# A change to a kernel

A Trainium2 kernel in Tile for eight cores. Each change is traced through the code before it is run; then its result is given, and at the end why.

## The inputs

From the reference program:

~~~python
kernel_name = 'mk_decoder_preln_d1_seqx_r4_ddf99a'
~~~

The reference program's inputs, by name, type and shape, before any split over the cores:

~~~text
x: bfloat16 [16, 256, 256]
ctx_1024: bfloat16 [16, 256, 256]
L0_attn_w_qkv: bfloat16 [256, 768]
L0_attn_w_out: bfloat16 [256, 256]
L0_xattn_igate_kernel: bfloat16 [768, 4]
L0_xattn_igate_bias: bfloat16 [4]
L0_xattn_fgate_kernel: bfloat16 [768, 4]
L0_xattn_fgate_bias: bfloat16 [4]
L0_xattn_outnorm_scale: bfloat16 [256]
L0_ffn_centroids: bfloat16 [16, 256]
L0_ffn_expert_biases: bfloat16 [16]
L0_ffn_Wr: bfloat16 [16, 256, 256]
L0_ffn_br: bfloat16 [16, 256]
L0_ffn_Ws: bfloat16 [2, 256, 256]
L0_ffn_bs: bfloat16 [2, 256]
~~~

## The kernel

This version passes the check below. Parts that the changes do not touch are left out, as marked.

~~~python
import ml_dtypes
import numpy as np
import concourse.bass as bass
import concourse.tile as tile
from concourse import mybir
F32 = mybir.dt.float32
BF16 = mybir.dt.bfloat16
ALU = mybir.AluOpType
ACT = mybir.ActivationFunctionType
AX = mybir.AxisListType
P = 128
BIG = 1.0e30
WARM_S = 0
def input_shard_spec():
    core = ("core_a", "core_b", "hbm")
    return {
        "x": (core, None, None),
        "ctx_1024": (core, None, None),
        "L0_ffn_Wr": (core, None, None),
    }
def _tables():
    inv = (1.0 / np.float32(10000.0) ** (np.arange(0, 16, 2, dtype=np.float32) / np.float32(16))).astype(np.float32)
    freqs = np.outer(np.arange(256, dtype=np.float32), inv).astype(np.float32)
    ct = np.repeat(np.cos(freqs), 2, axis=1)
    st = np.repeat(np.sin(freqs), 2, axis=1)
    st[:, 0::2] *= -1.0
    cs = np.tile(np.concatenate([ct.T, st.T], axis=0), (4, 1))
    i = np.arange(128)
# ... lines 29 to 42 left out
def kernel(tc, ins, outs):
# ... lines 44 to 51 left out
    V, S, G, T = nc.vector, nc.scalar, nc.gpsimd, nc.tensor
# ... lines 53 to 57 left out
    with tc.sbuf_pool(name="cst", bufs=1) as C, tc.sbuf_pool(name="wk", bufs=2) as WP, tc.psum_pool(name="ps", bufs=4) as PS:
        fixed = {}
        def view(ap, shape):
            n = int(np.prod(shape[1:]))
            ap = ap[0 : shape[0], 0:n]
            if len(shape) == 3:
                ap = ap.rearrange("p (a f) -> p a f", a=shape[1])
            if len(shape) == 4:
                ap = ap.rearrange("p (a b f) -> p a b f", a=shape[1], b=shape[2])
            return ap
        class W:
            @staticmethod
            def tile(shape, dt, name, tag, bufs=2):
                if fixed:
                    name, tag, bufs = name + "_f", tag + "_f", min(bufs, 2)
                return WP.tile(shape, dt, name=name, tag=tag, bufs=bufs)
        class FB:
            @staticmethod
            def tile(shape, dt, name, tag, bufs):
                return view(fixed[name], shape)
        def tr_tile(shape, dt=BF16):
            if fixed:
                return view(fixed["tr"], shape)
            return PS.tile(shape, dt, name="tr", tag="g", bufs=4)
        def mm_tile(shape, name="mm"):
            if fixed:
                return view(fixed[name], shape)
            return PS.tile(shape, F32, name=name, tag="g", bufs=4)
        with tc.block(schedule_with_timeline_sim=True):
            x_sb = C.tile([P, 4, 256], BF16, name="x_sb")
            xv = x.rearrange("b (t p) d -> p (b t) d", p=P)
            nc.sync.dma_start(out=x_sb[:, 0:2, :], in_=xv[:, 0:2, :])
            wq_sb = C.tile([P, 2, 768], BF16, name="wq_sb")
            nc.scalar.dma_start(out=wq_sb[:], in_=wqkv.rearrange("(c p) n -> p c n", p=P))
            ca = C.tile([P, 256], BF16, name="ca")
            nc.sync.dma_start(out=ca[:], in_=d_ca[:])
            S.preload_act_table_set("natural_log_exp_and_others")
            cst = C.tile([P, 256], F32, name="cst")
            nc.sync.dma_start(out=cst[:], in_=d_cs[:])
            nc.sync.dma_start(out=x_sb[:, 2:4, :], in_=xv[:, 2:4, :])
            wr_sb = C.tile([P, 2, 2, 256], BF16, name="wr_sb")
            nc.sync.dma_start(out=wr_sb[:], in_=Wr.rearrange("e (c p) d -> p e c d", p=P))
            ctx_sb = C.tile([P, 4, 256], BF16, name="ctx_sb")
            nc.sync.dma_start(out=ctx_sb[:], in_=ctx.rearrange("b (t p) d -> p (b t) d", p=P))
            cb = C.tile([P, 900], BF16, name="cb")
            nc.sync.dma_start(out=cb[:], in_=d_cb[:])
            wo_sb = C.tile([P, 2, 256], BF16, name="wo_sb")
            nc.sync.dma_start(out=wo_sb[:], in_=wout.rearrange("(c p) n -> p c n", p=P))
            nid4 = C.tile([4, 4], F32, name="nid4")
            nc.sync.dma_start(out=nid4[:], in_=d_nid[:])
            wg_sb = C.tile([P, 6, 2, 4], BF16, name="wg_sb")
            nc.sync.dma_start(out=wg_sb[:, :, 0, :], in_=wfg.rearrange("(c p) n -> p c n", p=P))
            nc.sync.dma_start(out=wg_sb[:, :, 1, :], in_=wig.rearrange("(c p) n -> p c n", p=P))
            gbrow = C.tile([1, 8], BF16, name="gbrow")
            nc.sync.dma_start(out=gbrow[:, 0:4], in_=bfg.rearrange("(o h) -> o h", o=1))
            nc.sync.dma_start(out=gbrow[:, 4:8], in_=big_.rearrange("(o h) -> o h", o=1))
            osc_row = C.tile([1, 256], BF16, name="osc_row")
            nc.sync.dma_start(out=osc_row[:], in_=osc.rearrange("(o d) -> o d", o=1))
            ws_sb = C.tile([P, 2, 2, 256], BF16, name="ws_sb")
            nc.sync.dma_start(out=ws_sb[:], in_=Ws.rearrange("e (c p) d -> p e c d", p=P))
            cen_sb = C.tile([16, 256], BF16, name="cen_sb")
            nc.sync.dma_start(out=cen_sb[:], in_=cen[:, :])
            eb_sb = C.tile([1, 16], BF16, name="eb_sb")
            nc.sync.dma_start(out=eb_sb[:], in_=eb.rearrange("(o e) -> o e", o=1))
            brs = C.tile([P, 256], BF16, name="brs")
# ... lines 123 to 130 left out
            eps = C.tile([P, 1], F32, name="eps")
            V.memset(eps[:], 1e-5)
            one_c = C.tile([P, 1], F32, name="one_c")
            V.memset(one_c[:], 1.0)
            ones_row = C.tile([1, 256], BF16, name="ones_row")
            G.memset(ones_row[:], 1.0)
            onesf = C.tile([4, 256], F32, name="onesf")
            G.memset(onesf[:], 1.0)
            vaug = C.tile([P, 2, 4, 2, 4, 17], BF16, name="vaug")
            G.memset(vaug[:].rearrange("p b g i h d -> p (b g i h) d")[:, :, 16:17], 1.0)
            vc = C.tile([P, 4, 4, 64], BF16, name="vc")
            ones_col = C.tile([P, 1], BF16, name="ones_col")
            V.memset(ones_col[:], 1.0)
            mrs = []
            for b in range(2):
                mr = C.tile([P, 256], BF16, name=f"mr{b}")
                G.memset(mr[:].bitcast(F32), 0.0)
                mrs.append(mr)
            gb2 = C.tile([1, 2, 8], BF16, name="gb2")
            junk = C.tile([P, 512], BF16, name="junk")
            V.memset(junk[:].bitcast(F32), 0.0)
            def warm(n, cols=512):
                pw = mm_tile([P, 512])
                for _ in range(n):
                    T.matmul(pw[:, 0:cols], lhsT=junk[:, 0:128], rhs=junk[:, 0:cols], start=True, stop=True)
            g4s = []
            for t in range(4):
                g4 = C.tile([P, 128], BF16, name=f"g4{t}")
# ... lines 159 to 162 left out
            for t in range(4):
                m = C.tile([P, 8], F32, name=f"m2f{t}")
                G.memset(m[:], 3.0e38)
                m2f.append(m)
            def rstd_of(src_tiles, n, tag):
                mv = W.tile([P, n, 2], F32, name=f"mv{tag}", tag=f"mv{tag}")
                sts = []
                for s in src_tiles:
                    st = W.tile([P, 6], F32, name="bnst", tag="bnst", bufs=4)
                    V.bn_stats(out=st[:], in_=s)
                    sts.append(st)
                for i, st in enumerate(sts):
                    V.bn_aggr(out=mv[:, i, :], in_=st[:])
                ln = W.tile([P, n], F32, name=f"ln{tag}", tag=f"ln{tag}")
                S.activation(out=ln[:], in_=mv[:, :, 1], func=ACT.Ln, bias=eps[:])
                rs = W.tile([P, n], F32, name=f"rs{tag}", tag=f"rs{tag}")
                S.activation(out=rs[:], in_=ln[:], func=ACT.Exp, scale=-0.5)
                return mv, rs
            wrt_my = C.tile([P, 2, 2, 256], BF16, name="wrt_my")
            wrt = C.tile([P, 8, 1024], BF16, name="wrt")
            def wprep(e):
                pt = tr_tile([P, 2, 256])
                for dc in range(2):
                    for oc in range(2):
                        T.transpose(pt[:, dc, oc * 128 : oc * 128 + 128], wr_sb[:, e, oc, dc * 128 : dc * 128 + 128], ident)
                V.tensor_copy(out=wrt_my[:, e, :, :], in_=pt[:])
                if e == 0:
                    return
                with tc.collective(replica_groups=[list(range(8))], shared_outs=[wrt[:]], sems=1) as cc:
                    (recv,) = cc.sems
                    inc = cc.remote_dma_broadcast_einops(
                        wrt[:], wrt_my[:].rearrange("p e c o -> p (e c o)"), remote_sem=recv, repeat="R p f -> S p R f"
                    )
                    cc.wait_inc(recv, inc, acquire=[wrt[:]])
            wpad = C.tile([P, 2, 32, 32], BF16, name="wpad")
            wqh = wq_sb[:, :, 0:512].rearrange("p c (h d) -> p c h d", d=16)
            def pad_weights(hs, copy):
                copy(out=wpad[:, :, hs, 0:16], in_=wqh[:, :, hs, :])
                for r in range(2):
                    copy(out=wpad[:, :, hs, 16 + r : 32 : 2], in_=wqh[:, :, hs, 1 - r : 16 : 2])
            xnT = C.tile([P, 2, 512], BF16, name="xnT")
            kT = C.tile([P, 2, 4, 256], BF16, name="kT")
            qT1 = C.tile([P, 2, 4, 256], BF16, name="qT1")
            x1 = C.tile([P, 4, 256], F32, name="x1")
            x2 = C.tile([P, 4, 256], F32, name="x2")
            oscb = C.tile([P, 256], BF16, name="oscb")
            ebb = C.tile([P, 16], BF16, name="ebb")
            ctxT = C.tile([P, 2, 512], BF16, name="ctxT")
            wsT = C.tile([P, 2, 256], BF16, name="wsT")
            cenT = C.tile([P, 2, 16], BF16, name="cenT")
            wg8 = C.tile([P, 4, 8], BF16, name="wg8")
            def front_stats(b):
                return rstd_of([x_sb[:, t, :] for t in (2 * b, 2 * b + 1)], 2, "a")
            def normed(src, b, mv_rs):
                mv, rs = mv_rs
                xns = []
                for i in range(2):
                    xn = W.tile([P, 256], BF16, name="xn", tag="xn", bufs=4)
                    V.tensor_scalar(out=xn[:], in0=src[:, 2 * b + i, :], scalar1=mv[:, i, 0:1], scalar2=rs[:, i : i + 1], op0=ALU.subtract, op1=ALU.mult)
                    xns.append(xn)
                return xns
            def front_tr(b, xns, copy):
                pt = tr_tile([P, 2, 256])
                for i in range(2):
                    for c in range(2):
                        T.transpose(pt[:, c, i * 128 : i * 128 + 128], xns[i][:, c * 128 : c * 128 + 128], ident)
                copy(out=xnT[:, :, b * 256 : b * 256 + 256], in_=pt[:])
            qcss = [C.tile([P, 4, 256], BF16, name=f"qcs{b}") for b in range(2)]
            def front_qk(b, g2, side):
                csb = cst[:].unsqueeze(1).to_broadcast([P, 2, 256])
                gs = slice(2 * g2, 2 * g2 + 2)
                hb, dst = ((0, qcss[b][:, gs, :]), (16, kT[:, b, gs, :]))[side]
                pp = mm_tile([P, 2, 256])
                for k in range(2):
                    h0 = hb + 8 * g2 + 4 * k
                    for c in range(2):
                        T.matmul(
                            pp[:, k, :],
                            lhsT=wpad[:, c, h0 : h0 + 4, :].rearrange("p h d -> p (h d)"),
                            rhs=xnT[:, c, b * 256 : b * 256 + 256],
                            start=c == 0,
                            stop=c == 1,
                        )
                V.tensor_tensor(out=dst, in0=pp[:], in1=csb, op=ALU.mult)
            def front_perm(b, g2, copy):
                pr = mm_tile([P, 2, 256])
                for k in range(2):
                    T.matmul(pr[:, k, :], lhsT=perm, rhs=qcss[b][:, 2 * g2 + k, :], start=True, stop=True)
                copy(out=qT1[:, b, 2 * g2 : 2 * g2 + 2, :], in_=pr[:])
            def front_v(b):
                pv = mm_tile([P, 2, 256])
                for i in range(2):
                    t = 2 * b + i
                    for c in range(2):
                        T.matmul(pv[:, i, :], lhsT=xnT[:, c, t * 128 : t * 128 + 128], rhs=wq_sb[:, c, 512:768], start=c == 0, stop=c == 1)
                for i in range(2):
                    S.copy(out=vaug[:, b, :, i, :, 0:16], in_=pv[:, i, :].rearrange("p (g h d) -> p g h d", g=4, h=4))
            def scores(PA, b, s_):
                g, jp = divmod(s_, 2)
                ps = PA.tile([P, 2, 512], F32, name="sc", tag="sc", bufs=2)
                for jj in range(WARM_S):
                    T.matmul(ps[:, jj, 384:512], lhsT=junk[:, 0:128], rhs=junk[:, 0:128], start=True, stop=True)
                for jj in range(2):
                    j = 2 * jp + jj
                    r = slice(32 * j, 32 * j + 32)
                    T.matmul(ps[:, jj, 0:256], lhsT=kT[r, b, g, 0:128], rhs=qT1[r, b, g, :], start=True, stop=True)
                    T.matmul(ps[:, jj, 256:384], lhsT=kT[r, b, g, 128:256], rhs=qT1[r, b, g, 128:256], start=True, stop=True)
                return ps
            def probs(ps):
                pT = W.tile([P, 2, 512], BF16, name="pT", tag="pT", bufs=4)
                S.activation(out=pT[:, :, 0:384], in_=ps[:, :, 0:384], func=ACT.Exp, scale=0.25)
                dg = pT[:].rearrange("p j (a m) -> p j a m", a=2)[:, :, :, 0:128]
                G.affine_select(out=dg, in_=dg, pattern=[[0, 2], [0, 2], [1, 128]], compare_op=ALU.is_ge, fill=0.0, base=0, channel_multiplier=-1)
                return pT
            ria = C.tile([P, 2, 2, 16], F32, name="ria")
            on = C.tile([P, 2, 2, 2, 2, 64], BF16, name="on")
# ... lines 279 to 301 left out
            def out_tr(b, i, copy):
                pt = tr_tile([P, 2, 128])
                for c in range(2):
                    T.transpose(pt[:, c, :], on[:, b, c, i].rearrange("p g f -> p (g f)"), ident)
                oTs[b, i] = W.tile([P, 2, 128], BF16, name="oT", tag="oT", bufs=4)
                copy(out=oTs[b, i][:], in_=pt[:])
            def out_proj(b, i):
                t = 2 * b + i
                pa = mm_tile([P, 256])
                for c in range(2):
                    T.matmul(pa[:], lhsT=oTs[b, i][:, c, :], rhs=wo_sb[:, c, :], start=c == 0, stop=c == 1)
                V.tensor_tensor(out=x1[:, t, :], in0=pa[:], in1=x_sb[:, t, :], op=ALU.add)
            def redo(b):
                kf = kT[:].rearrange("p b g t -> p (b g t)")
                qf = qT1[:].rearrange("p b g t -> p (b g t)")
                vf = vaug[:].rearrange("p b g i h d -> p (b g i h d)")
                onr = W.tile([P, 2, 2, 2, 64], BF16, name="onr", tag="onr", bufs=1)
                of = onr[:].rearrange("p c g i f -> p (c g i f)")
                with tc.For_i(0, 4, 1) as ig:
                    qc = W.tile([P, 256], BF16, name="qc", tag="qc", bufs=1)
                    V.tensor_copy(out=qc[:], in_=qf[:, bass.ds(ig * 256 + b * 1024, 256)])
                    kc = W.tile([P, 256], BF16, name="kc", tag="kc", bufs=1)
                    V.tensor_copy(out=kc[:], in_=kf[:, bass.ds(ig * 256 + b * 1024, 256)])
                    va = W.tile([P, 2, 4, 17], BF16, name="va", tag="va", bufs=1)
                    V.tensor_copy(out=va[:].rearrange("p i h d -> p (i h d)"), in_=vf[:, bass.ds(ig * 136 + b * 544, 136)])
                    bk = mm_tile([P, 512])
                    oacc = bk[:, 256:392].rearrange("p (i h d) -> p i h d", i=2, h=4)
                    for h in range(4):
                        r = slice(32 * h, 32 * h + 32)
                        sn = W.tile([P, 512], F32, name="sn", tag="sn", bufs=1)
                        T.matmul(bk[:, 0:128], lhsT=qc[r, 0:128], rhs=kc[r, 0:128], start=True, stop=True)
                        V.tensor_copy(out=sn[:, 0:128], in_=bk[:, 0:128])
                        T.matmul(bk[:, 0:256], lhsT=qc[r, 128:256], rhs=kc[r, :], start=True, stop=True)
                        V.tensor_copy(out=sn[:, 128:384], in_=bk[:, 0:256])
                        dg = sn[:].rearrange("p (a m) -> p a m", a=2)[:, :, 0:128]
                        G.affine_select(out=dg, in_=dg, pattern=[[0, 2], [-1, 128]], compare_op=ALU.is_ge, fill=-BIG, base=0, channel_multiplier=1)
                        nm = W.tile([P, 2], F32, name="nmr", tag="nmr", bufs=1)
                        V.tensor_reduce(out=nm[:, 0:1], in_=sn[:, 0:128], axis=AX.X, op=ALU.max, negate=True)
                        V.tensor_reduce(out=nm[:, 1:2], in_=sn[:, 128:384], axis=AX.X, op=ALU.max, negate=True)
                        V.tensor_scalar(out=nm[:], in0=nm[:], scalar1=0.25, scalar2=None, op0=ALU.mult)
                        pb = W.tile([P, 384], BF16, name="pb", tag="pb", bufs=1)
                        S.activation(out=pb[:, 0:128], in_=sn[:, 0:128], func=ACT.Exp, scale=0.25, bias=nm[:, 0:1])
                        S.activation(out=pb[:, 128:384], in_=sn[:, 128:384], func=ACT.Exp, scale=0.25, bias=nm[:, 1:2])
                        pt = tr_tile([P, 384])
                        for k in range(3):
                            T.transpose(pt[:, 128 * k : 128 * k + 128], pb[:, 128 * k : 128 * k + 128], ident)
                        pT = W.tile([P, 384], BF16, name="pTr", tag="pTr", bufs=1)
                        V.tensor_copy(out=pT[:], in_=pt[:])
                        v0, v1 = va[:, 0, h, :], va[:, 1, h, :]
                        T.matmul(oacc[:, 0, h, :], lhsT=pT[:, 0:128], rhs=v0, start=True, stop=True)
                        T.matmul(oacc[:, 1, h, :], lhsT=pT[:, 128:256], rhs=v0, start=True, stop=False)
                        T.matmul(oacc[:, 1, h, :], lhsT=pT[:, 256:384], rhs=v1, start=False, stop=True)
                    ov = oacc.rearrange("p i h d -> p (i h) d")
                    ri = W.tile([P, 8], F32, name="rir", tag="rir", bufs=1)
                    V.reciprocal(out=ri[:], in_=ov[:, :, 16])
                    V.tensor_tensor(
                        out=of[:, bass.ds(ig * 128, 128)].rearrange("p (h d) -> p h d", d=16),
                        in0=ov[:, :, 0:16],
                        in1=ri[:].unsqueeze(2).to_broadcast([P, 8, 16]),
                        op=ALU.mult,
                    )
                for c in range(2):
                    V.tensor_copy(out=on[:, b, c], in_=onr[:, c].rearrange("p g i f -> p i g f"))
                for i in range(2):
                    out_tr(b, i, V.tensor_copy)
                    out_proj(b, i)
                mlstm_tr(b, normed(x1, b, mlstm_stats(b)))
            def redo_if_unsafe(PB, fl, cms):
                flag = nc.values_load(fl[0:1, 0:1], skip_runtime_bounds_check_because="the flag is a comparison result, 0 or 1")
                fast = {k: gt[k, 1] for k in ("at", "et")}
                kept_gt, kept_cvs = dict(gt), dict(cvs)
                with tc.If(flag != 0, preferred_fallthrough_block=False):
                    hs = [PB.tile([P, 512], F32, name=f"fb{k}", tag="h", bufs=4) for k in range(3)]
                    mm = PS.tile([P, 512], F32, name="mm", tag="g", bufs=4)
                    tr = PS.tile([P, 512], BF16, name="tr", tag="g", bufs=4)
                    fixed.update(mm=mm, tr=tr, pf=hs[0], pk=hs[0], pd=hs[0], prow=hs[1], cv=hs[1], pcs=hs[2])
                    for b in range(2):
                        redo(b)
                        gates_ctx(FB, b)
                        gates_q(b)
                        gates_cs(b)
                        gates_e(b)
                        for h in range(4):
                            qk_raw(FB, b, h, V.tensor_copy)
                        for h in range(4):
                            cm = decay(FB, b, h)
                            if b == 0:
                                values(b, h, cm)
                            else:
                                V.tensor_copy(out=cms[b, h][:], in_=cm[:])
                        if b == 0:
                            mlstm_out(b)
                        else:
                            for k, dst in fast.items():
                                V.tensor_copy(out=dst[:], in_=gt[k, b][:])
                    fixed.clear()
                gt.update(kept_gt)
                cvs.update(kept_cvs)
            def unsafe_flag():
                mx = W.tile([P, 2], BF16, name="mx", tag="mx")
                rr = ria[:].rearrange("p b c h -> p (b c h)")
                V.tensor_reduce(out=mx[:, 0:1], in_=rr, axis=AX.X, op=ALU.max)
                V.tensor_reduce(out=mx[:, 1:2], in_=rr, axis=AX.X, op=ALU.min)
                pm = tr_tile([1, 2, 128])
                for k in range(2):
                    T.transpose(pm[:, k, :], mx[:, k : k + 1], ident)
                m2 = W.tile([1, 2], F32, name="m2", tag="m2")
                V.tensor_reduce(out=m2[:, 0:1], in_=pm[:, 0, :], axis=AX.X, op=ALU.max)
                V.tensor_reduce(out=m2[:, 1:2], in_=pm[:, 1, :], axis=AX.X, op=ALU.min)
                lo = W.tile([1, 1], F32, name="lo", tag="lo")
                V.tensor_scalar(out=lo[:], in0=m2[:, 1:2], scalar1=1e-25, scalar2=None, op0=ALU.is_lt)
                fl = W.tile([1, 1], mybir.dt.int32, name="fl", tag="fl")
                V.scalar_tensor_tensor(out=fl[:], in0=m2[:, 0:1], scalar=1e15, in1=lo[:], op0=ALU.is_gt, op1=ALU.max)
                return fl
            def prep_ctxT(b):
                pt = tr_tile([P, 2, 256])
                for i in range(2):
                    for c in range(2):
                        T.transpose(pt[:, c, i * 128 : i * 128 + 128], ctx_sb[:, 2 * b + i, c * 128 : c * 128 + 128], ident)
                V.tensor_copy(out=ctxT[:, :, b * 256 : b * 256 + 256], in_=pt[:])
            def prep_vc(b, copy):
                pv = mm_tile([P, 2, 256])
                for i in range(2):
                    for c in range(2):
                        tk = slice((2 * b + i) * 128, (2 * b + i) * 128 + 128)
                        T.matmul(pv[:, i, c * 128 : c * 128 + 128], lhsT=ctxT[:, c, tk], rhs=cenb, start=True, stop=True)
                copy(out=vc[:, 2 * b : 2 * b + 2, :, :], in_=pv[:].rearrange("p i (h d) -> p i h d", d=64))
            def prep_gw():
                wgv = wg_sb[:].rearrange("p c g h -> p c (g h)")
                G.tensor_scalar(out=wg8[:, 0:2], in0=wgv[:, 0:2], scalar1=8.0, scalar2=None, op0=ALU.mult)
                G.tensor_tensor(out=wg8[:, 2:4], in0=wgv[:, 2:4], in1=wgv[:, 4:6], op=ALU.add)
                G.tensor_copy(out=gb2[:], in_=gbrow[:].unsqueeze(1).to_broadcast([1, 2, 8]))
                G.tensor_tensor(out=wsm[:], in0=ws_sb[:, 0], in1=ws_sb[:, 1], op=ALU.add)
            wsm = C.tile([P, 2, 256], BF16, name="wsm")
            def prep_b():
                po = mm_tile([P, 272])
                T.matmul(po[:, 0:256], lhsT=ones_row[:, 0:128], rhs=osc_row[:], start=True, stop=True)
                T.matmul(po[:, 256:272], lhsT=ones_row[:, 0:128], rhs=eb_sb[:], start=True, stop=True)
                V.tensor_copy(out=oscb[:], in_=po[:, 0:256])
                V.tensor_copy(out=ebb[:], in_=po[:, 256:272])
                pt = tr_tile([P, 2, 256])
                for dc in range(2):
                    for oc in range(2):
                        T.transpose(pt[:, dc, oc * 128 : oc * 128 + 128], wsm[:, oc, dc * 128 : dc * 128 + 128], ident)
                V.tensor_scalar(out=wsT[:], in0=pt[:], scalar1=0.5, scalar2=None, op0=ALU.mult)
                pt = tr_tile([P, 2, 16])
                for c in range(2):
                    T.transpose(pt[:, c, :], cen_sb[:, c * 128 : c * 128 + 128], ident[0:16, 0:16])
                V.tensor_copy(out=cenT[:], in_=pt[:])
            qTs = [C.tile([P, 2, 256], BF16, name=f"mq{b}") for b in range(2)]
            def mlstm_stats(b):
                return rstd_of([x1[:, t, :] for t in (2 * b, 2 * b + 1)], 2, "b")
            def mlstm_tr(b, xns, dve=False):
                pt = tr_tile([P, 2, 256])
                for i in range(2):
                    for c in range(2):
                        T.transpose(pt[:, c, i * 128 : i * 128 + 128], xns[i][:, c * 128 : c * 128 + 128], ident)
                if dve:
                    V.tensor_scalar(out=qTs[b][:], in0=pt[:], scalar1=0.125, scalar2=None, op0=ALU.mult)
                else:
                    S.mul(out=qTs[b][:], in_=pt[:], mul=0.125)
            gt = {}
            def gates_ctx(PB, b):
                o = b * 256
                pf = PB.tile([P, 2, 8], F32, name="pf", tag="h", bufs=4)
                prow = PB.tile([4, 256], F32, name="prow", tag="h", bufs=4)
                T.matmul(pf[:].rearrange("p i k -> p (i k)"), lhsT=ones_row[:, 0:128], rhs=gb2[:].rearrange("p i k -> p (i k)"), start=True, stop=False, skip_group_check=True)
                for i in range(2):
                    for c in range(2):
                        T.matmul(pf[:, i, :], lhsT=ctxT[:, c, o + i * 128 : o + i * 128 + 128], rhs=wg8[:, 2 + c, :], start=False, stop=False, skip_group_check=True)
                T.matmul(prow[:], lhsT=gbrow[:, 4:8], rhs=ones_row[:], start=True, stop=False, skip_group_check=True)
                for c in range(2):
                    T.matmul(prow[:], lhsT=wg8[:, 2 + c, 4:8], rhs=ctxT[:, c, o : o + 256], start=False, stop=False, skip_group_check=True)
                gt["pf", b], gt["prow", b] = pf, prow
            def gates_q(b):
                pf, prow = gt["pf", b], gt["prow", b]
                qT = qTs[b]
                for i in range(2):
                    for c in range(2):
                        T.matmul(pf[:, i, :], lhsT=qT[:, c, i * 128 : i * 128 + 128], rhs=wg8[:, c, :], start=False, stop=c == 1, skip_group_check=True)
                for c in range(2):
                    T.matmul(prow[:], lhsT=wg8[:, c, 4:8], rhs=qT[:, c, :], start=False, stop=False, skip_group_check=True)
                lf = W.tile([P, 2, 4], F32, name="lf", tag="lf")
                ex = W.tile([P, 2, 4], F32, name="ex", tag="ex")
                fp = pf[:, :, 0:4]
                S.activation(out=ex[:], in_=fp, func=ACT.Abs)
                S.activation(out=ex[:], in_=ex[:], func=ACT.Exp, scale=-1.0)
                S.activation(out=ex[:], in_=ex[:], func=ACT.Ln, bias=one_c[:])
                V.scalar_tensor_tensor(out=lf[:], in0=fp, scalar=0.0, in1=ex[:], op0=ALU.min, op1=ALU.subtract)
                lfh = W.tile([P, 2, 4], BF16, name="lfh", tag="lfh")
                lfl = W.tile([P, 2, 4], BF16, name="lfl", tag="lfl")
                V.tensor_copy(out=lfh[:], in_=lf[:])
                V.tensor_tensor(out=lfl[:], in0=lf[:], in1=lfh[:], op=ALU.subtract)
                ai = W.tile([P, 2, 4], F32, name="ai", tag="ai")
                V.tensor_copy(out=ai[:], in_=pf[:, :, 4:8])
                gt["lf", b], gt["ai", b] = (lfh, lfl), ai
            def gates_cs(b):
                prow, lfs = gt["prow", b], gt["lf", b]
                mr = mrs[b]
                for tl in lfs:
                    T.matmul(prow[:], lhsT=tl[:, 0, :], rhs=ntri2, start=False, stop=False, skip_group_check=True)
                    T.matmul(prow[:, 128:256], lhsT=tl[:, 1, :], rhs=ntri, start=False, stop=tl is lfs[1], skip_group_check=True)
                M = W.tile([4, 256], F32, name="M", tag="M")
                V.tensor_tensor_scan(out=M[:], data0=onesf[:], data1=prow[:], initial=-3.0e38, op0=ALU.mult, op1=ALU.max)
                V.tensor_scalar(out=mr[0:4], in0=M[:], scalar1=-1.0, scalar2=None, op0=ALU.mult)
                V.scalar_tensor_tensor(out=mr[32:36], in0=M[:], scalar=-1.0, in1=mr[0:4], op0=ALU.mult, op1=ALU.subtract)
                pcs = mm_tile([P, 3, 2, 4], "pcs")
                def cs_mm(dst, i, last):
                    todo = [(ntri, 0)] if i == 0 else [(nones, 0), (ntri, 1)]
                    todo = [(w, tl[:, ii, :]) for tl in lfs for w, ii in todo]
                    for k, (w, rhs) in enumerate(todo):
                        T.matmul(dst, lhsT=w, rhs=rhs, start=k == 0, stop=last and k == len(todo) - 1, skip_group_check=True)
                for i in range(2):
                    cs_mm(pcs[:, 0, i, :], i, True)
                at = W.tile([P, 2, 4], F32, name="at", tag="at")
                V.tensor_tensor(out=at[:], in0=gt["ai", b][:], in1=pcs[:, 0], op=ALU.add)
                gt["pcs", b], gt["at", b], gt["M", b] = pcs, at, M
                gt["cs_mm", b] = cs_mm
            def gates_e(b):
                pcs, M = gt["pcs", b], gt["M", b]
                for i in range(2):
                    gt["cs_mm", b](pcs[:, 1, i, :], i, False)
                    T.matmul(pcs[:, 1, i, :], lhsT=M[:, i * 128 : i * 128 + 128], rhs=nid4[:], start=False, stop=True, skip_group_check=True)
                et = W.tile([P, 2, 4], F32, name="et", tag="et")
                S.activation(out=et[:], in_=pcs[:, 1], func=ACT.Exp)
                gt["et", b] = et
            cvs = {}
            qks = C.tile([P, 8, 384], BF16, name="qks")
            def qk_raw(PB, b, h, copy):
                o = b * 256
                qT = qTs[b]
                r = slice(64 * (h % 2), 64 * (h % 2) + 64)
                hp = h // 2
                pk = PB.tile([P, 384], F32, name="pk", tag="h", bufs=4)
                T.matmul(pk[:, 0:256], lhsT=ctxT[r, hp, o : o + 128], rhs=qT[r, hp, :], start=True, stop=True)
                T.matmul(pk[:, 256:384], lhsT=ctxT[r, hp, o + 128 : o + 256], rhs=qT[r, hp, 128:256], start=True, stop=True)
                copy(out=qks[:, 4 * b + h, :], in_=pk[:])
            def decay(PB, b, h):
                hb = 4 * b + h
                at, mr = gt["at", b], mrs[b]
                pd = PB.tile([P, 384], F32, name="pd", tag="h", bufs=4)
                T.matmul(pd[:, 0:256], lhsT=hcol[:, h : h + 1].to_broadcast([P, 128]), rhs=mr[:], start=True, stop=True)
                T.matmul(pd[:, 256:384], lhsT=hcol[:, h : h + 1].to_broadcast([P, 128]), rhs=mr[:, 128:256], start=True, stop=True)
                D = W.tile([P, 512], BF16, name="D", tag="D", bufs=4)
                S.activation(out=D[:, 0:256], in_=pd[:, 0:256], func=ACT.Exp, bias=at[:, 0, h : h + 1])
                S.activation(out=D[:, 256:384], in_=pd[:, 256:384], func=ACT.Exp, bias=at[:, 1, h : h + 1])
                dg = D[:].rearrange("p (a m) -> p a m", a=2)[:, :, 0:128]
                G.affine_select(out=dg, in_=dg, pattern=[[0, 2], [1, 128]], compare_op=ALU.is_ge, fill=0.0, base=0, channel_multiplier=-1)
                cm = W.tile([P, 384], BF16, name="cm", tag="cm", bufs=4)
                V.tensor_tensor(out=cm[:], in0=qks[:, hb, :], in1=D[:, 0:384], op=ALU.mult)
                return cm
            def values(b, h, cm):
                t0, t1_ = 2 * b, 2 * b + 1
                if h == 0:
                    cvs[b] = mm_tile([P, 2, 4, 64], "cv")
                cv = cvs[b]
                dn = gt["pcs", b][:, 2]
                T.matmul(cv[:, 0, h, :], lhsT=cm[:, 0:128], rhs=vc[:, t0, h, :], start=True, stop=True)
                T.matmul(dn[:, 0, h : h + 1], lhsT=cm[:, 0:128], rhs=ones_col[:], start=True, stop=True)
                T.matmul(cv[:, 1, h, :], lhsT=cm[:, 128:256], rhs=vc[:, t0, h, :], start=True, stop=False)
                T.matmul(cv[:, 1, h, :], lhsT=cm[:, 256:384], rhs=vc[:, t1_, h, :], start=False, stop=True)
                T.matmul(dn[:, 1, h : h + 1], lhsT=cm[:, 128:256], rhs=ones_col[:], start=True, stop=False)
                T.matmul(dn[:, 1, h : h + 1], lhsT=cm[:, 256:384], rhs=ones_col[:], start=False, stop=True)
            def mlstm_out(b):
                Ts = (2 * b, 2 * b + 1)
                cv = cvs[b]
                et = gt["et", b]
                dn = gt["pcs", b][:, 2]
                sq = W.tile([P, 2, 4, 64], F32, name="sq", tag="sq")
                ss = W.tile([P, 2, 4], F32, name="ss", tag="ss")
                for i in range(2):
                    S.activation(out=sq[:, i], in_=cv[:, i], func=ACT.Square)
                den = W.tile([P, 2, 4], F32, name="den", tag="den")
                V.scalar_tensor_tensor(out=den[:], in0=dn, scalar=-1.0, in1=et[:], op0=ALU.mult, op1=ALU.max)
                V.tensor_tensor(out=den[:], in0=den[:], in1=dn, op=ALU.max)
                V.tensor_scalar(out=den[:], in0=den[:], scalar1=1e-6, scalar2=None, op0=ALU.add)
                r = W.tile([P, 2, 4], F32, name="r", tag="r")
                V.reciprocal(out=r[:], in_=den[:])
                for i in range(2):
                    V.tensor_reduce(out=ss[:, i], in_=sq[:, i], axis=AX.X, op=ALU.add)
                V.tensor_tensor(out=ss[:], in0=ss[:], in1=r[:], op=ALU.mult)
                V.tensor_tensor(out=ss[:], in0=ss[:], in1=r[:], op=ALU.mult)
                S.activation(out=ss[:], in_=ss[:], func=ACT.Ln, scale=1.0 / 64, bias=eps[:])
                S.activation(out=ss[:], in_=ss[:], func=ACT.Exp, scale=-0.5)
                V.tensor_tensor(out=r[:], in0=r[:], in1=ss[:], op=ALU.mult)
                nm = W.tile([P, 2, 4, 64], BF16, name="nm", tag="nm")
                for i, t in enumerate(Ts):
                    V.tensor_tensor(out=nm[:, i], in0=cv[:, i], in1=r[:, i].unsqueeze(2).to_broadcast([P, 4, 64]), op=ALU.mult)
                    nv = nm[:, i].rearrange("p h d -> p (h d)")
                    V.tensor_tensor(out=nv, in0=nv, in1=oscb[:], op=ALU.mult)
                    V.tensor_tensor(out=x2[:, t, :], in0=nv, in1=x1[:, t, :], op=ALU.add)
            osb = C.tile([P, 4, 256], BF16, name="osb")
            oall = C.tile([P, 4, 8, 256], BF16, name="oall")
            ms = {}
            def moe_u(t):
                mv, rs = rstd_of([x2[:, t, :]], 1, "c")
                ub = W.tile([P, 256], BF16, name="ub", tag="ub")
                V.tensor_scalar(out=ub[:], in0=x2[:, t, :], scalar1=mv[:, 0, 0:1], scalar2=rs[:], op0=ALU.subtract, op1=ALU.mult)
                s1 = W.tile([P, 2], F32, name="s1", tag="s1")
                G.tensor_scalar(out=s1[:, 0:1], in0=rs[:], scalar1=1.0, scalar2=None, op0=ALU.add)
                G.tensor_tensor(out=s1[:, 1:2], in0=rs[:], in1=mv[:, 0, 0:1], op=ALU.mult)
                xu = W.tile([P, 256], F32, name="xu", tag="xu", bufs=4)
                G.tensor_scalar(out=xu[:], in0=x2[:, t, :], scalar1=s1[:, 0:1], scalar2=s1[:, 1:2], op0=ALU.mult, op1=ALU.subtract)
                pt = tr_tile([P, 2, 128])
                for c in range(2):
                    T.transpose(pt[:, c, :], ub[:, c * 128 : c * 128 + 128], ident)
                uT = W.tile([P, 2, 128], BF16, name="uT", tag="uT", bufs=4)
                S.copy(out=uT[:], in_=pt[:])
                ms[t] = [uT, xu]
            def moe_route(t):
# ... lines 612 to 616 left out
                sc = W.tile([P, 16], F32, name="scr", tag="scr")
                V.tensor_tensor(out=sc[:], in0=pr[:], in1=ebb[:], op=ALU.add)
                m8 = W.tile([P, 8], F32, name="m8", tag="m8")
                V.max(out=m8[:], in_=sc[:])
                nmx = W.tile([P, 1], F32, name="nmx", tag="nmx")
                V.tensor_scalar(out=nmx[:], in0=m8[:, 0:1], scalar1=-1.0, scalar2=None, op0=ALU.mult)
                e = W.tile([P, 16], F32, name="e", tag="e")
                es = W.tile([P, 1], F32, name="es", tag="es")
                S.activation(out=e[:], in_=sc[:], func=ACT.Exp, bias=nmx[:], accum_out=es[:])
                V.tensor_copy(out=m2f[t][:, 0:2], in_=m8[:, 0:2])
                rep = W.tile([P, 16], F32, name="rep", tag="rep")
# ... lines 628 to 631 left out
            def moe_gT(t):
                pg = tr_tile([P, 128])
                T.transpose(pg[:], g4s[t][:], ident)
                gT = W.tile([P, 128], BF16, name="gT", tag="gT", bufs=4)
                V.tensor_copy(out=gT[:], in_=pg[:])
                ms[t] += [gT, None, {}]
            def moe_base(PM, t):
                uT, gT = ms[t][0], ms[t][2]
                po = ms[t][3] = PM.tile([P, 256], F32, name="po", tag="po", bufs=2)
                for c in range(2):
                    T.matmul(po[:], lhsT=uT[:, c, :], rhs=wsT[:, c, :], start=c == 0, stop=False)
                T.matmul(po[:], lhsT=gT[:], rhs=brs[:], start=False, stop=False)
            def moe_gu(PM, t, k):
                uT, gT = ms[t][0], ms[t][2]
                pb = PM.tile([P, 4, 128], F32, name="pb", tag="pb", bufs=2)
# ... lines 647 to 649 left out
                gbc = W.tile([P, 4, 128], BF16, name="gbc", tag="gbc", bufs=4)
                S.copy(out=gbc[:], in_=pb[:])
                gu = W.tile([P, 4, 2, 128], BF16, name="gu", tag="gu", bufs=8)
                V.tensor_tensor(
                    out=gu[:],
                    in0=uT[:].unsqueeze(1).to_broadcast([P, 4, 2, 128]),
                    in1=gbc[:].unsqueeze(2).to_broadcast([P, 4, 2, 128]),
                    op=ALU.mult,
                )
                ms[t][4][k] = gu
            def moe_mm(t, k):
                po, gu = ms[t][3], ms[t][4][k]
                for e4 in range(4):
                    e_ = 4 * k + e4
                    for c in range(2):
                        off = (e_ % 2) * 512 + c * 256
                        T.matmul(po[:], lhsT=gu[:, e4, c, :], rhs=wrt[:, e_ // 2, off : off + 256], start=False, stop=e_ == 15 and c == 1)
            def moe_out(t):
                xu, po = ms[t][1], ms[t][3]
                V.tensor_tensor(out=osb[:, t, :], in0=po[:], in1=xu[:], op=ALU.add)
            def gather(t):
                with tc.collective(replica_groups=[list(range(8))], shared_outs=[oall[:, t]], sems=1) as cc:
                    (recv,) = cc.sems
                    inc = cc.remote_dma_broadcast_einops(oall[:, t], osb[:, t, :], remote_sem=recv, repeat="R p f -> S p R f")
                    cc.wait_inc(recv, inc, acquire=[oall[:, t]])
                b, i = divmod(t, 2)
                ov = out.rearrange("(r b) (t p) d -> t b p r d", b=2, p=P)
                nc.sync.dma_start(out=ov[i, b], in_=oall[:, t])
            PE, DVE = mybir.EngineType.PE, mybir.EngineType.DVE
            VC = V.tensor_copy
            warm(10)
            st0 = front_stats(0)
            pad_weights(slice(0, 16), VC)
            xn0 = normed(x_sb, 0, st0)
            front_tr(0, xn0, S.copy)
            pad_weights(slice(16, 32), VC)
            warm(3)
            st1 = front_stats(1)
            front_qk(0, 0, 0)
            front_qk(0, 0, 1)
            front_qk(0, 1, 0)
            xn1 = normed(x_sb, 1, st1)
            front_perm(0, 0, S.copy)
            front_qk(0, 1, 1)
            front_v(0)
            front_tr(1, xn1, VC)
            front_perm(0, 1, S.copy)
            prep_gw()
            steps = [(b, s_) for b in range(2) for s_ in range(8)]
            st = {}
            with tc.psum_pool(name="psa", bufs=2) as PA:
                extra = {
                    0: [lambda: front_qk(1, 0, 0)],
                    1: [lambda: front_qk(1, 0, 1)],
                    2: [lambda: front_v(1)],
                    3: [lambda: front_qk(1, 1, 0)],
                    4: [lambda: front_qk(1, 1, 1)],
                    5: [lambda: front_perm(1, 0, VC)],
                    6: [lambda: front_perm(1, 1, VC)],
                    7: [lambda: prep_ctxT(0)],
                    8: [lambda: prep_ctxT(1)],
                    9: [lambda: out_tr(0, 0, VC), lambda: out_tr(0, 1, VC)],
                    10: [lambda: out_proj(0, 0), lambda: out_proj(0, 1), lambda: st.update(x0=normed(x1, 0, mlstm_stats(0)))],
                    11: [lambda: wprep(0)],
                    13: [lambda: wprep(1)],
                    14: [lambda: mlstm_tr(0, st["x0"], True)],
                }
                pend = [scores(PA, *steps[0]), scores(PA, *steps[1])]
                pTs = []
                for k, sb in enumerate(steps):
                    pTs.append(probs(pend[k]))
                    if k + 2 < 16:
                        pend.append(scores(PA, *steps[k + 2]))
                    if k > 0:
                        pv_step(*steps[k - 1], pTs[k - 1])
                    for f in extra.get(k, ()):
                        f()
                pv_step(*steps[15], pTs[15])
            with tc.psum_pool(name="psb", bufs=4) as PB:
                gates_ctx(PB, 0)
                gates_q(0)
                out_tr(1, 0, S.copy)
                out_tr(1, 1, S.copy)
                qk_raw(PB, 0, 0, S.copy)
                out_proj(1, 0)
                out_proj(1, 1)
                x1q = normed(x1, 1, mlstm_stats(1))
                gates_cs(0)
                qk_raw(PB, 0, 1, S.copy)
                fl = unsafe_flag()
                prep_vc(0, S.copy)
                gates_e(0)
                cms = {}
                cms[0, 0] = decay(PB, 0, 0)
                cms[0, 1] = decay(PB, 0, 1)
                qk_raw(PB, 0, 2, S.copy)
                qk_raw(PB, 0, 3, S.copy)
                mlstm_tr(1, x1q)
                gates_ctx(PB, 1)
                cms[0, 2] = decay(PB, 0, 2)
                values(0, 0, cms[0, 0])
                gates_q(1)
                cms[0, 3] = decay(PB, 0, 3)
                values(0, 1, cms[0, 1])
                qk_raw(PB, 1, 0, S.copy)
                values(0, 2, cms[0, 2])
                qk_raw(PB, 1, 1, S.copy)
                prep_b()
                values(0, 3, cms[0, 3])
                mlstm_out(0)
                gates_cs(1)
                qk_raw(PB, 1, 2, S.copy)
                qk_raw(PB, 1, 3, S.copy)
                prep_vc(1, S.copy)
                gates_e(1)
                cms[1, 0] = decay(PB, 1, 0)
                cms[1, 1] = decay(PB, 1, 1)
                cms[1, 2] = decay(PB, 1, 2)
                cms[1, 3] = decay(PB, 1, 3)
                redo_if_unsafe(PB, fl, cms)
            with tc.psum_pool(name="psm", bufs=2) as PM:
                moe_u(0)
                moe_u(1)
                moe_route(0)
                for h in range(4):
                    values(1, h, cms[1, h])
                moe_route(1)
                moe_gT(0)
                for k in range(4):
                    moe_gu(PM, 0, k)
                mlstm_out(1)
                moe_gT(1)
                moe_base(PM, 0)
                moe_mm(0, 0)
                moe_mm(0, 1)
                moe_u(2)
                moe_gu(PM, 1, 0)
                moe_gu(PM, 1, 1)
                moe_mm(0, 2)
                moe_route(2)
                moe_gu(PM, 1, 2)
                moe_gu(PM, 1, 3)
                moe_mm(0, 3)
                moe_gT(2)
                moe_u(3)
                moe_base(PM, 1)
                moe_out(0)
                gather(0)
                moe_mm(1, 0)
                moe_route(3)
                moe_mm(1, 1)
                moe_gT(3)
                for t in range(1, 4):
                    if t + 1 < 4:
                        moe_gu(PM, t + 1, 0)
                        moe_gu(PM, t + 1, 1)
                    moe_mm(t, 2)
                    if t + 1 < 4:
                        moe_gu(PM, t + 1, 2)
                        moe_gu(PM, t + 1, 3)
                        moe_base(PM, t + 1)
                    moe_mm(t, 3)
                    moe_out(t)
                    gather(t)
                    if t + 1 < 4:
                        moe_mm(t + 1, 0)
                        moe_mm(t + 1, 1)
~~~

## The check

Each version is built for the chip and then run in the instruction-level simulator with its race detector on. The run must end, and the outputs must be finite and agree with the reference within bounds. A version can fail by a data race, a semaphore race, a deadlock, NaN or inf, wrong values, a read of memory that it has not written, or a refusal by the build. The simulator fills memory that was never written with NaN and refuses most reads of bytes that still belong to an earlier tile. Tile gives a tile its slot at its first write; tiles of one tag take their slots in the order in which the code first writes them, while other ready work may be reordered; a deadlock over slots is found when the kernel is built.

## Change 1, to the kernel above

~~~diff
--- before.py
+++ after.py
@@ -366,37 +366,29 @@
                     out_tr(b, i, V.tensor_copy)
                     out_proj(b, i)
                 mlstm_tr(b, normed(x1, b, mlstm_stats(b)))
-            def redo_if_unsafe(PB, fl, cms):
+            def redo_if_unsafe(PB, fl, cms, nqk):
                 flag = nc.values_load(fl[0:1, 0:1], skip_runtime_bounds_check_because="the flag is a comparison result, 0 or 1")
-                fast = {k: gt[k, 1] for k in ("at", "et")}
-                kept_gt, kept_cvs = dict(gt), dict(cvs)
+                kept = dict(gt)
                 with tc.If(flag != 0, preferred_fallthrough_block=False):
-                    hs = [PB.tile([P, 512], F32, name=f"fb{k}", tag="h", bufs=4) for k in range(3)]
-                    mm = PS.tile([P, 512], F32, name="mm", tag="g", bufs=4)
+                    h0, h1 = [PB.tile([P, 512], F32, name=f"fb{k}", tag="h", bufs=4) for k in range(2)]
+                    mm, pcs = [PS.tile([P, 512], F32, name=k, tag="g", bufs=4) for k in ("mm", "pcs")]
                     tr = PS.tile([P, 512], BF16, name="tr", tag="g", bufs=4)
-                    fixed.update(mm=mm, tr=tr, pf=hs[0], pk=hs[0], pd=hs[0], prow=hs[1], cv=hs[1], pcs=hs[2])
-                    for b in range(2):
-                        redo(b)
-                        gates_ctx(FB, b)
-                        gates_q(b)
-                        gates_cs(b)
-                        gates_e(b)
-                        for h in range(4):
-                            qk_raw(FB, b, h, V.tensor_copy)
-                        for h in range(4):
-                            cm = decay(FB, b, h)
-                            if b == 0:
-                                values(b, h, cm)
-                            else:
-                                V.tensor_copy(out=cms[b, h][:], in_=cm[:])
-                        if b == 0:
-                            mlstm_out(b)
-                        else:
-                            for k, dst in fast.items():
-                                V.tensor_copy(out=dst[:], in_=gt[k, b][:])
+                    fixed.update(mm=mm, tr=tr, pf=h0, pk=h0, pd=h0, prow=h1, pcs=pcs)
+                    redo(0)
+                    gates_ctx(FB, 0)
+                    gates_q(0)
+                    gates_cs(0)
+                    gates_e(0)
+                    V.tensor_copy(out=kept["et", 0][:], in_=gt["et", 0][:])
+                    for h in range(4):
+                        qk_raw(FB, 0, h, V.tensor_copy)
+                        cm = decay(FB, 0, h)
+                        V.tensor_copy(out=cms[h][:], in_=cm[:])
+                    redo(1)
+                    for h in range(nqk):
+                        qk_raw(FB, 1, h, V.tensor_copy)
                     fixed.clear()
-                gt.update(kept_gt)
-                cvs.update(kept_cvs)
+                gt.update(kept)
             def unsafe_flag():
                 mx = W.tile([P, 2], BF16, name="mx", tag="mx")
                 rr = ria[:].rearrange("p b c h -> p (b c h)")
@@ -711,8 +703,8 @@
                     9: [lambda: out_tr(0, 0, VC), lambda: out_tr(0, 1, VC)],
                     10: [lambda: out_proj(0, 0), lambda: out_proj(0, 1), lambda: st.update(x0=normed(x1, 0, mlstm_stats(0)))],
                     11: [lambda: wprep(0)],
-                    13: [lambda: wprep(1)],
-                    14: [lambda: mlstm_tr(0, st["x0"], True)],
+                    14: [lambda: wprep(1)],
+                    12: [lambda: mlstm_tr(0, st["x0"], True)],
                 }
                 pend = [scores(PA, *steps[0]), scores(PA, *steps[1])]
                 pTs = []
@@ -728,36 +720,37 @@
             with tc.psum_pool(name="psb", bufs=4) as PB:
                 gates_ctx(PB, 0)
                 gates_q(0)
+                qk_raw(PB, 0, 0, S.copy)
                 out_tr(1, 0, S.copy)
                 out_tr(1, 1, S.copy)
-                qk_raw(PB, 0, 0, S.copy)
+                gates_cs(0)
                 out_proj(1, 0)
                 out_proj(1, 1)
                 x1q = normed(x1, 1, mlstm_stats(1))
-                gates_cs(0)
+                gates_e(0)
                 qk_raw(PB, 0, 1, S.copy)
                 fl = unsafe_flag()
                 prep_vc(0, S.copy)
-                gates_e(0)
                 cms = {}
                 cms[0, 0] = decay(PB, 0, 0)
                 cms[0, 1] = decay(PB, 0, 1)
                 qk_raw(PB, 0, 2, S.copy)
                 qk_raw(PB, 0, 3, S.copy)
                 mlstm_tr(1, x1q)
+                cms[0, 2] = decay(PB, 0, 2)
+                cms[0, 3] = decay(PB, 0, 3)
+                qk_raw(PB, 1, 0, S.copy)
+                redo_if_unsafe(PB, fl, [cms[0, h] for h in range(4)], 1)
+                values(0, 0, cms[0, 0])
                 gates_ctx(PB, 1)
-                cms[0, 2] = decay(PB, 0, 2)
-                values(0, 0, cms[0, 0])
                 gates_q(1)
-                cms[0, 3] = decay(PB, 0, 3)
                 values(0, 1, cms[0, 1])
-                qk_raw(PB, 1, 0, S.copy)
                 values(0, 2, cms[0, 2])
+                values(0, 3, cms[0, 3])
+                gates_cs(1)
+                mlstm_out(0)
                 qk_raw(PB, 1, 1, S.copy)
                 prep_b()
-                values(0, 3, cms[0, 3])
-                mlstm_out(0)
-                gates_cs(1)
                 qk_raw(PB, 1, 2, S.copy)
                 qk_raw(PB, 1, 3, S.copy)
                 prep_vc(1, S.copy)
@@ -766,7 +759,6 @@
                 cms[1, 1] = decay(PB, 1, 1)
                 cms[1, 2] = decay(PB, 1, 2)
                 cms[1, 3] = decay(PB, 1, 3)
-                redo_if_unsafe(PB, fl, cms)
             with tc.psum_pool(name="psm", bufs=2) as PM:
                 moe_u(0)
                 moe_u(1)
~~~

### Trace

1. The hunks, in order.
 - `redo_if_unsafe` gains `nqk`. It takes two `h` tiles (`h0`, `h1`) and three `g` tiles (`mm`, `pcs`, `tr`), drops `cv` from `fixed`, repairs batch 0 up to `cms` and `et`, and repairs batch 1 only up to `qTs[1]` and `nqk` slices of `qks`.
 - `extra`: `wprep(1)` moves from 13 to 14, and `mlstm_tr(0, ...)` from 14 to 12.
 - The `psb` section: `qk_raw(0,0)`, `gates_cs(0)`, `gates_e(0)`, the batch-0 decays, `redo_if_unsafe`, the `values(0, h)` calls, `gates_ctx(1)`, `gates_q(1)`, `gates_cs(1)` and `mlstm_out(0)` change places relative to `prep_b()` and the `qk_raw(1, h)` calls.
 - The call `redo_if_unsafe(PB, fl, cms)` at the end of the section is removed.

2. Do the names and shapes in the If hold? `fixed` has keys mm, tr, pf, pk, pd, prow, pcs. The calls inside are `redo`, `gates_ctx`, `gates_q`, `gates_cs`, `gates_e`, `qk_raw`, `decay`. Their lookups are `mm` and `tr` in `redo`, `pf`/`prow` in `gates_ctx`, `pcs` in `gates_cs`, `pk` and `pd` in the last two. `cv` is asked for only by `values`, which no longer runs there. `view(fixed["pcs"], [P,3,2,4])` takes 24 of 512 columns, and prow takes rows 0:4 and 256 columns. All keys are present. `cms` is now a list, and `cms[h]` indexes 0 to 3 correctly.

3. Are there slots for the three `g` tiles? PS has 4. At the If, tiles still to be read later are `gt["pcs", 0]` (its part 2 serves `values` and `mlstm_out`); `cvs[0]` is not yet made, since `values(0, 0, ...)` now follows. The tiles of `out_tr`, `out_proj`, `unsafe_flag`, `prep_vc(0)` and `mlstm_tr(1)` have had their last read. 1 + 3 = 4, an exact fit. For `h`, pf and prow of batch 0 end in `gates_q(0)` and `gates_cs(0)`, and the pk and pd tiles end at their copies and Exps; `gates_ctx(PB, 1)` comes after. Two of four are wanted, so this does not block.

4. Does the repaired state reach the later readers? `kept = dict(gt)` holds the fast tiles of batch 0. Inside, `gt["et", 0]` becomes an `_f` tile, and its value is copied to `kept["et", 0]`. `at` and `M` of batch 0 have no reader after the four decays. `pcs` of the kept dict is written in part 2 by `values` only afterwards. `gt.update(kept)` restores every key, because the block writes only keys of batch 0 that already exist. For batch 1, `redo(1)` ends in `mlstm_tr(1, ...)`, so qTs[1] is new. `qk_raw(PB, 1, 0, ...)` ran before the If, and `range(nqk)` with nqk 1 redoes just that one; slices 5 to 7 are made later from the new qTs[1]. This agrees.

5. `cm` slots: `tag="cm", bufs=4` holds cms[0,0] to cms[0,3], all written before the first `values`. `decay(PB, 1, 0)` is written after the `values(0, h)` reads, so slots come free in order. In the If the tag is `cm_f`, separate.

6. The `extra` move: `mlstm_tr(0, st["x0"], True)` at trip 12 needs `st["x0"]`, set at trip 10. `wprep(1)` at 14 follows `wprep(0)` at 11, and `wrt` is first read in `moe_mm`. Both orders stand.

7. The new order of the batch-0 tail: `values(0, 3, ...)`, `gates_cs(1)`, `mlstm_out(0)`, `qk_raw(PB, 1, 1, S.copy)`, `prep_b()`. What does `mlstm_out(0)` read? `cvs[0]`, kept pcs, et, `eps`, x1 and, in its last loop, `V.tensor_tensor(out=nv, in0=nv, in1=oscb[:], op=ALU.mult)`. Who writes `oscb`? `oscb = C.tile([P, 256], BF16, name="oscb")` only allocates. The printed writer is `V.tensor_copy(out=oscb[:], in_=po[:, 0:256])` in `prep_b`. Before the change `prep_b()` stood ahead of `values(0, 3, ...)` and `mlstm_out(0)`; now it stands after `mlstm_out(0)`.

8. Could an earlier write of `oscb` exist? `osc_row` is loaded by DMA, but that is the [1, 256] row, not the broadcast tile. Left-out lines 123 to 162 precede the creation of `oscb`. `pv_step` and `moe_route` are partly left out and not judged; nothing printed has them touch it. The If body does not call `prep_b` either. Could the scheduler hoist the copy over the read? Tile derives dependencies from the code's order, so a write after a read is ordered behind it, not ahead. Both are on VectorE, too. The read at t = 0, i = 0 thus meets `oscb` with no previous write, on either side of the branch.

9. Other `prep_b` products: `ebb`, `wsT` and `cenT` are read in the MoE section, after `prep_b()`; those are unaffected. `mlstm_out(1)` also comes later. Only batch 0's output scale is hit.

10. Weighing: the slot fits and the restored dictionaries close. The read of `oscb` before `prep_b` is certain on every schedule. The forecast is a read of memory never written, met in `mlstm_out(0)`. Were it let through, the NaN fill would spread into x2; a slot given only at first write could instead make the build stop. The first form is the likelier report.

Verdict before the run: it reads memory that it has not written, or goes out of bounds (chance of passing: 3 in 100).

### Result

The version read memory that it had not written, or went out of bounds.

~~~text
concourse.bass_interp.WorkerFailure: Worker process crashed during simulation: 1 (exit code 1), 2 (exit code 1), 3 (exit code 1), 4 (exit code 1), 5 (exit code 1), 6 (exit code 1), 7 (exit code 1), 8 (exit code 1)
Worker 1 raised RuntimeError: Attempt to read data for sbuf tensor oscb_190 (id: 49) accessed memory that's uninitialized
(The other workers' errors are in this exception's `raised`, and on stderr.)
~~~

## Trying a fix

Step 7 found it: worker 1's uninitialized `oscb_190` is the `oscb` tile, read by `mlstm_out(0)` ahead of `prep_b()`. The repair must put the write first; between `values(0, 2, ...)` and `values(0, 3, ...)`, its old neighbours, only `pcs` and `cv` of batch 0 hold `g` slots.

~~~diff
--- before.py
+++ after.py
@@ -747,9 +747,9 @@
                 values(0, 1, cms[0, 1])
                 values(0, 2, cms[0, 2])
+                prep_b()
                 values(0, 3, cms[0, 3])
                 gates_cs(1)
                 mlstm_out(0)
                 qk_raw(PB, 1, 1, S.copy)
-                prep_b()
                 qk_raw(PB, 1, 2, S.copy)
                 qk_raw(PB, 1, 3, S.copy)
~~~

`prep_b` now fills `oscb` before its first reader, and its inputs `osc_row`, `eb_sb`, `wsm` and `cen_sb` are ready earlier. Its three short `g` tiles share two free slots beside `pcs` and `cv`, so no slot deadlock is expected. The other risk is a second fault in the moved branch that the crash hid; its slots and repaired values recount correctly, so a pass is likely. Chance of passing: 88 in 100.

The patched version passed the check.

The run confirms that `prep_b()` ahead of `mlstm_out(0)` cures the fault, in a version not run on a chip. The rest of the change stays; what it gives up is starting `values(0, 3, ...)`, `gates_cs(1)` and `mlstm_out(0)` before `prep_b()` in the code. By the code, directly before `mlstm_out(0)` would also put the write first. "its old neighbours" is false of `values(0, 2, ...)`: `qk_raw(PB, 1, 1, S.copy)` stood directly before `prep_b()`.

## Why change 1 failed

The deciding rule, that memory must be written before it is read, comes from the check and the message; the ordering comes from the code. Before the change, `prep_b()` stood ahead of `mlstm_out(0)`, so the multiply depended on the copy. The output could not be trusted on a chip either (not run): the multiply would take whatever bytes SBUF held, and the result goes into `x2` for batch 0.

The trace in hindsight. Step 7 decided it, with step 8 closing off an earlier writer.

False, without bearing on the verdict: step 1 says that every call it lists in the `psb` section changes places relative to `prep_b()` and the `qk_raw(1, h)` calls. `qk_raw(0,0)`, `gates_cs(0)`, `gates_e(0)` and the batch-0 decays stand before all of those in both versions, and move only among other calls. `values(0, 2, ...)` keeps its place too: in both versions it stands after `qk_raw(PB, 1, 0, S.copy)` and before `qk_raw(PB, 1, 1, S.copy)` and `prep_b()`.

Step 8 is inexact on what is left out: of lines 123 to 162 only 123 to 130 and 159 to 162 are, and these stand before the line that creates `oscb`; of `pv_step` no line of the definition is printed, so it is not just "partly left out". Step 8 left `pv_step` unjudged; the message settles that no write came before the read. Step 10's doubt about a build stop is settled too: the program was built and simulated. The pass of the patched version supports the slot count of step 3, since a deadlock over slots is found at the build whichever branch is taken. It supports the values of step 4 only for the branch the test took; the other branch is not shown to have run.

To carry over. When calls are reordered in a kernel whose helpers share fixed tiles, list the tiles that each moved helper reads or writes, and check that the bytes of each are still written earlier in the code than they are read.
